# A change to a kernel

A Trainium2 kernel in Tile for eight cores. Each change is traced through the code before it is run; then its result is given, and at the end why.

## The inputs

From the reference program:

~~~python
kernel_name = 'mk_adaln_d1_jaxref_r8_93625d'
~~~

The reference program's inputs, by name, type and shape, before any split over the cores:

~~~text
L0_attn_x: bfloat16 [4, 512, 512]
L0_attn_wq_a: bfloat16 [128, 512]
L0_attn_q_a_ln_w: bfloat16 [128]
L0_attn_wq_b: bfloat16 [4096, 128]
L0_attn_wkv_a: bfloat16 [96, 512]
L0_attn_kv_a_ln_w: bfloat16 [32]
L0_attn_wkv_b: bfloat16 [6144, 32]
L0_attn_wo: bfloat16 [512, 4096]
L0_ffn_w_gate: bfloat16 [1376, 512]
L0_ffn_w_up: bfloat16 [1376, 512]
L0_ffn_w_down: bfloat16 [512, 1376]
L0_c: bfloat16 [4, 512]
L0_wmod: bfloat16 [512, 3072]
~~~

## The kernel

This version passes the check below. Lines that stand in the diff are not repeated here, as marked.

~~~python
import contextlib
import math
import ml_dtypes
import numpy as np
import concourse.bass as bass
import concourse.tile as tile
from concourse import mybir
BF = mybir.dt.bfloat16
F32 = mybir.dt.float32
F16 = mybir.dt.float16
ALU = mybir.AluOpType
AF = mybir.ActivationFunctionType
AX = mybir.AxisListType
P = 128
NCORES = 8
GROUPS = [list(range(8))]
BATCH = ("core_a", "core_b")
ALL = ("core_a", "core_b", "hbm")
SCALE = 128 ** -0.5 * (0.1 * math.log(128.0) + 1.0) ** 2
NEG = -1e30
NI = 1376
IC = 172
def input_shard_spec():
    return {
        "L0_attn_x": (BATCH, None, None),
        "L0_c": (BATCH, None),
        "L0_attn_wq_b": (ALL, None),
        "L0_attn_wkv_b": (ALL, None),
        "L0_attn_wo": (None, ALL),
        "L0_ffn_w_gate": (ALL, None),
        "L0_ffn_w_up": (ALL, None),
        "L0_ffn_w_down": (ALL, None),
    }
def _slots(p):
    return [3 - p, p, 1 - p, 2 - 2 * p]
def _tables():
    dim, base, factor = 64, 10000.0, 128.0
    def corr(r):
        return dim * math.log(1024 / (r * 2 * math.pi)) / (2 * math.log(base))
    low = max(math.floor(corr(32.0)), 0)
    high = min(math.ceil(corr(1.0)), dim - 1)
    hi = high + 0.001 if low == high else float(high)
    ramp = np.clip((np.arange(dim // 2, dtype=np.float32) - low) / (hi - low), 0.0, 1.0)
    keep = 1.0 - ramp
    extra = 1.0 / base ** (np.arange(0, dim, 2, dtype=np.float32) / dim)
    inv = extra / factor * (1.0 - keep) + extra * keep
    f = np.outer(np.arange(512, dtype=np.float32), inv)
    cos, sin = np.cos(f).astype(np.float32), np.sin(f).astype(np.float32)
    tk = np.zeros((2, P, 4, 2, 32), np.float32)
    tq = np.zeros((2, P, 2, 2, 256), np.float32)
    for p in range(2):
        for s, t in enumerate(_slots(p)):
            tk[p, :, s, 0] = cos[t * P:(t + 1) * P]
            tk[p, :, s, 1] = sin[t * P:(t + 1) * P]
            if s < 2:
                c = np.repeat(cos[t * P:(t + 1) * P].T, 4, axis=0)
                d = np.repeat(sin[t * P:(t + 1) * P].T, 4, axis=0)
                for j in range(2):
                    tq[p, :, 0, j, s * P:(s + 1) * P] = c
                    tq[p, :, 1, j, s * P:(s + 1) * P] = d
    cst = np.zeros((P, 448), np.float32)
    cst[:, 0:128] = np.eye(P)
    q, k = np.arange(P)[:, None], np.arange(P)[None, :]
    cst[:, 128:256] = np.where(k <= q, 0.0, NEG)
    cst[:, 320:448] = np.where(k <= q, 0.0, NEG).T
    for i in range(32):
        cst[64 + 2 * i, 256 + i] = 1.0
        cst[64 + 2 * i + 1, 256 + 32 + i] = 1.0
    bf = ml_dtypes.bfloat16
    return (tk.reshape(2 * P, 256), tq.astype(np.float16).reshape(2 * P, 1024), cst.astype(bf),
            np.eye(P, dtype=np.float16))
def kernel(tc: tile.TileContext, ins: dict, outs: list) -> None:
    nc = tc.nc
    out = outs[0]
    x, c, wmod = ins["L0_attn_x"], ins["L0_c"], ins["L0_wmod"]
    wqa, wkva = ins["L0_attn_wq_a"], ins["L0_attn_wkv_a"]
    wqb, wkvb, wo = ins["L0_attn_wq_b"], ins["L0_attn_wkv_b"], ins["L0_attn_wo"]
    wg, wu, wd = ins["L0_ffn_w_gate"], ins["L0_ffn_w_up"], ins["L0_ffn_w_down"]
    tk_np, tq_np, cst_np, idh_np = _tables()
    tk_d = nc.inline_tensor(tk_np, name="tabk")
    tq_d = nc.inline_tensor(tq_np, name="tabq")
    cst_d = nc.inline_tensor(cst_np, name="tabc")
    idh_d = nc.inline_tensor(idh_np, name="tabi")
    par = nc.partition_id() % 2
    with contextlib.ExitStack() as ctx:
        wp = ctx.enter_context(tc.sbuf_pool(name="w", bufs=1))
        work = ctx.enter_context(tc.sbuf_pool(name="work", bufs=3))
        pmm = ctx.enter_context(tc.psum_pool(name="pmm", bufs=3))
        pst = ctx.enter_context(tc.psum_pool(name="pst", bufs=3))
        pac = ctx.enter_context(tc.psum_pool(name="pac", bufs=2))
        def mm(shape, dt=F32):
            return pmm.tile(shape, dt, tag="mm", name="mm")
        def st(shape, dt=F32):
            return pst.tile(shape, dt, tag="st", name="st")
        def ac(shape, dt=F32):
            return pac.tile(shape, dt, tag="acc", name="acc")
        def W(shape, dt, name):
            return wp.tile(shape, dt, name=name)
        xs = W([P, 4, 512], BF, "xs")
        cst = W([P, 448], BF, "cst")
        idh = W([P, P], F16, "idh")
# ... lines 102 to 108 stand in the diff
            nc.sync.dma_start(out=wmt[i][:], in_=wmv[:, :, 512 * i:512 * i + 512])
        wmv = wmod[:, :].rearrange("(k p) n -> p k n", p=P)
        wq_sb = W([P, 4, 128], BF, "wq_sb")
        wk_sb = W([64, 4, 32], BF, "wk_sb")
        wv_sb = W([P, 4, 32], BF, "wv_sb")
        kvb = wkvb[:, :].rearrange("(h d) r -> d h r", d=192)
        tk = W([P, 4, 64], F32, "tk")
        tq = W([P, 2, 512], F16, "tq")
        qlwB = W([P, P], BF, "qlwB")
        kvw = W([P, 32], BF, "kvw")
        wo_sb = W([P, 4, 512], BF, "wo_sb")
# ... lines 120 to 153 stand in the diff
        wcat = W([P, 3, 32, 4], F16, "wcat")
        ps = mm([P, 4, 32])
        ps2 = mm([P, 2, 4, 32])
        for h in range(4):
            nc.tensor.matmul(ps[:, h, :], wq_sb[0:64, h, :], wk_sb[:, h, :], start=True, stop=True)
        for h in range(4):
            nc.tensor.matmul(ps2[:, :, h, :], wq_sb[64:128, h, :], cst[64:128, 256:320], start=True, stop=True)
        nc.scalar.copy(wcat[:, 0].rearrange("p r h -> p h r"), ps[:])
        nc.vector.tensor_copy(wcat[:, 1:3].rearrange("p j r h -> p j h r"), ps2[:])
        wq_all = W([P, 8, 384], F16, "wq_all")
        with tc.collective(replica_groups=GROUPS, shared_outs=[wq_all[:]], sems=1) as cc:
            inc = cc.remote_dma_broadcast_einops(wq_all[:], wcat[:].rearrange("p j r h -> p (j r h)"), remote_sem=cc.sems[0], repeat="R p f -> S p R f")
            cc.wait_inc(cc.sems[0], inc, acquire=[wq_all[:]])
        wT = W([P, 4, 224], BF, "wT")
        ps = mm([P, 4, 96], BF)
        for k in range(4):
            nc.tensor.transpose(ps[:, k, :], wqkv[0:96, 1, P * k:P * (k + 1)], ident[0:96, 0:96])
        nc.scalar.copy(wT[:, :, 0:96], ps[:])
        ps = mm([P, 4, 128], BF)
        for k in range(4):
            nc.tensor.transpose(ps[:, k, :], wqkv[:, 0, P * k:P * (k + 1)], ident)
        nc.scalar.copy(wT[:, :, 96:224], ps[:])
        mv = W([P, 4, 2], F32, "mv")
        xT = W([P, 4, 512], BF, "xT")
        for s in range(4):
            bs = work.tile([P, 6], F32, tag="bs", name="bs")
            nc.vector.bn_stats(bs[:], xs[:, s, :])
            nc.vector.bn_aggr(mv[:, s, :], bs[:])
            ps = mm([P, 4, P], BF)
            for k in range(4):
                nc.tensor.transpose(ps[:, k, :], xs[:, s, P * k:P * (k + 1)], ident)
            nc.scalar.copy(xT[:, :, P * s:P * (s + 1)], ps[:])
        v5 = W([P, 4], F32, "v5")
        nc.vector.tensor_scalar(v5[:], mv[:, :, 1], 1e-5, None, ALU.add)
        ep = W([P, 4], F32, "ep")
# ... lines 189 to 199 stand in the diff
        for s in range(4):
            nc.tensor.transpose(ps[:, s, :], stt[:, s, :], idh[:])
        nc.vector.tensor_copy(augT[:], ps[:])
        e = W([P, 4], F32, "silu_e")
        nc.scalar.activation(e[:], cT[:], AF.Exp, scale=-1.0)
        nc.vector.tensor_scalar(e[:], e[:], 1.0, None, ALU.add)
        nc.vector.reciprocal(e[:], e[:])
        nc.vector.tensor_tensor(e[:], cT[:], e[:], ALU.mult)
        scH = W([P, 2, 4], BF, "scH")
        nc.vector.tensor_copy(scH[:, 0], e[:])
        nc.vector.tensor_tensor(scH[:, 1], e[:], scH[:, 0], ALU.subtract)
        def modcol(i):
            ps = mm([P, 4])
            for m in range(4):
                for k in range(8):
                    nc.tensor.matmul(ps[:, m:m + 1], wmt[i][:, k % 4, P * m:P * (m + 1)], scH[:, k // 4, k % 4:k % 4 + 1],
                                     start=(k == 0), stop=(k == 7))
            return ps
        ca = W([P, 4], F32, "ca")
        sca = W([P, 4, 2], F16, "sca")
        ps = modcol(1)
        nc.vector.tensor_scalar(ca[:], ps[:], 1.0, None, ALU.add)
        nc.vector.tensor_scalar(sca[:, :, 0], ca[:], -1.0, None, ALU.mult)
        ps = modcol(0)
        nc.vector.tensor_copy(sca[:, :, 1], ps[:])
        wS = W([P, 4, 224], F16, "wS")
        for k in range(4):
            nc.vector.tensor_scalar(wS[:, k, :], wT[:, k, :], ca[:, k:k + 1], None, ALU.mult)
        augW = W([2, 224], F16, "augW")
        ps = mm([2, 224])
        for k in range(4):
            nc.tensor.matmul(ps[:], sca[:, k, :], wT[:, k, :], start=(k == 0), stop=(k == 3))
        nc.vector.tensor_copy(augW[:], ps[:])
        psq = st([P, 2, P])
        psk = st([P, 4, 96])
        def latent(dst, s, lo, hi):
            for k in range(4):
                nc.tensor.matmul(dst, xT[:, k, P * s:P * (s + 1)], wS[:, k, lo:hi], start=(k == 0), stop=False)
            nc.tensor.matmul(dst, augT[:, s, :], augW[:, lo:hi], start=False, stop=True)
        for s in range(2):
            latent(psq[:, s, :], s, 96, 224)
        for s in range(4):
            latent(psk[:, s, :], s, 0, 96)
        rr = W([P, 6], F32, "rr")
        junk = W([P, 2, P], F32, "junk")
        ss = W([P, 6], F32, "ss")
# ... lines 246 to 253 stand in the diff
        for s in range(2):
            nc.vector.scalar_tensor_tensor(qn[:, s, :], psq[:, s, :], rr[:, s:s + 1], qlwB[:], ALU.mult, ALU.mult)
            nc.tensor.transpose(ps[:, s, :], qn[:, s, :], idh[:])
        nc.vector.tensor_copy(qlT[:], ps[:].rearrange("p a b -> p (a b)"))
        Q = wp.tile([P, 32, 256], F16, tag="Qo", name="Q")
        def qproj(g):
# ... lines 260 to 269 stand in the diff
            v = work.tile([P, 2, 256], F16, tag="v", name="v")
# ... lines 271 to 287 stand in the diff
        nc.gpsimd.memset(kcat[:, :, 96:97], 1.0)
        tkv = tk[:].rearrange("p s (a f) -> p s a f", a=2)
        kpe = psk[:, :, 32:96].rearrange("p s (f t) -> p s f t", t=2)
        ra = W([P, 4, 4, 32], F32, "ra")
        nc.vector.tensor_tensor(ra[:, 0], kpe[:, :, :, 0], tkv[:, :, 0, :], ALU.mult)
        nc.vector.tensor_tensor(ra[:, 1], kpe[:, :, :, 1], tkv[:, :, 1, :], ALU.mult)
        nc.vector.tensor_tensor(ra[:, 2], kpe[:, :, :, 1], tkv[:, :, 0, :], ALU.mult)
        nc.vector.tensor_tensor(ra[:, 3], kpe[:, :, :, 0], tkv[:, :, 1, :], ALU.mult)
        nc.vector.tensor_tensor(kcat[:, :, 32:64], ra[:, 0], ra[:, 1], ALU.subtract)
        nc.vector.tensor_tensor(kcat[:, :, 64:96], ra[:, 2], ra[:, 3], ALU.add)
        for s in range(4):
            nc.vector.scalar_tensor_tensor(kvaug[:, s, 0:32], psk[:, s, 0:32], rr[:, 2 + s:3 + s], kvw[:], ALU.mult, ALU.mult)
        nc.vector.tensor_copy(kcat[:, :, 0:32], kvaug[:, :, 0:32])
        KT = W([97, 4, P], F16, "KT")
        ps = mm([97, 4, P], F16)
        for s in range(4):
            nc.tensor.transpose(ps[:, s, :], kcat[:, s, :], idh[:])
        nc.scalar.copy(KT[:], ps[:])
# ... lines 306 to 358 stand in the diff
            for h in range(4):
                nc.tensor.matmul(acc[:, h, bass.ds(par, 1), :], e3[:, h, :], kvaug[:, 3, :], start=True, stop=False, skip_group_check=True)
                nc.tensor.matmul(acc[:, h, 0, :], e0[:, h, :], kvaug[:, 0, :], start=False, stop=False, skip_group_check=True)
                nc.tensor.matmul(acc[:, h, 0, :], e1[:, h, 0, :], kvaug[:, 1, :], start=False, stop=False, skip_group_check=True)
                nc.tensor.matmul(acc[:, h, 0, :], e2[:, h, :], kvaug[:, 2, :], start=False, stop=False, skip_group_check=True)
                nc.tensor.matmul(acc[:, h, 1, :], e1[:, h, 1, :], kvaug[:, 1, :], start=False, stop=True, skip_group_check=True)
            av = acc[:].rearrange("p h t r -> p t h r")
# ... lines 366 to 371 stand in the diff
            nc.scalar.copy(OT[:, g, :], pt[:].rearrange("p a b -> p (a b)"))
        asum = W([P, 4], F32, "asum")
        aall = W([P, 8, 4], F32, "aall")
        scl = W([P, 4], F32, "scl")
        thr = W([P, 2, 4], F32, "thr")
        s3 = W([P, 1], F32, "s3")
        wvo_all = W([P, 8, 512], F16, "wvo_all")
        tgu = W([P, 2, 4, IC], BF, "tgu")
        td = W([P, 11, 64], BF, "td")
        gu_all = W([P, 2, 4, 8, IC], BF, "gu_all")
        d_all = W([P, 8, 704], BF, "d_all")
        def prep_sums():
            nc.gpsimd.memset(asum[:], 0.0)
            jk = one.tile([86, NI], BF, tag="g1", name="jk")
            nc.scalar.activation(jk[:, 0:1024], wgu[:, 0].rearrange("p a n -> p (a n)"), AF.Abs, accum_out=asum[0:86, 0:1])
            nc.scalar.activation(jk[:, 0:1024], wgu[:, 1].rearrange("p a n -> p (a n)"), AF.Abs, accum_out=asum[0:86, 1:2])
            nc.scalar.activation(jk[0:64, :], wd_sb[:], AF.Abs, accum_out=asum[0:64, 2:3])
            with tc.collective(replica_groups=GROUPS, shared_outs=[aall[:]], sems=1, stream="a") as cc:
                inc = cc.remote_dma_broadcast_einops(aall[:], asum[:], remote_sem=cc.sems[0], repeat="R p f -> S p R f")
                cc.wait_inc(cc.sems[0], inc, acquire=[aall[:]])
        def prep_thr():
            ps = ac([P, 8, 4])
            nc.tensor.matmul(ps[:].rearrange("p a b -> p (a b)"), ones32[:], aall[:].rearrange("p a b -> p (a b)"), start=True, stop=True)
            nc.vector.tensor_reduce(scl[:], ps[:].rearrange("p a b -> p b a"), AX.X, ALU.add)
            nc.vector.tensor_scalar(scl[:], scl[:], 1.0 / (NI * 512), None, ALU.mult)
            nc.vector.tensor_scalar(thr[:, 0], scl[:], 1e-5, 0.5, ALU.add, ALU.mult)
            nc.vector.tensor_scalar(thr[:, 1], thr[:, 0], -1.0, None, ALU.mult)
# ... lines 399 to 411 stand in the diff
                    for a in range(2):
                        nc.tensor.transpose(ps[:, k, 86 * a:86 * a + 86], qt[:, 512 * a + P * k:512 * a + P * (k + 1)], ident[0:86, 0:86])
                nc.scalar.copy(tgu[:, i], ps[:])
            else:
                ps = ac([P, 11, 64], BF)
                for k in range(11):
                    m = min(P, NI - P * k)
                    nc.tensor.transpose(ps[0:m, k, :], qt[0:64, P * k:P * k + m], ident[0:64, 0:64])
                nc.gpsimd.memset(td[:, 10, :], 0.0)
                nc.scalar.copy(td[:, 0:10, :], ps[:, 0:10, :])
                nc.scalar.copy(td[0:96, 10, :], ps[0:96, 10, :])
        def prep_gather():
            for i in range(2):
                with tc.collective(replica_groups=GROUPS, shared_outs=[gu_all[:, i]], sems=1, stream=f"g{i}") as cc:
                    inc = cc.remote_dma_broadcast_einops(gu_all[:, i], tgu[:, i], remote_sem=cc.sems[0], repeat="R p b i -> S p b R i")
                    cc.wait_inc(cc.sems[0], inc, acquire=[gu_all[:, i]])
            with tc.collective(replica_groups=GROUPS, shared_outs=[d_all[:]], sems=1, stream="d") as cc:
                inc = cc.remote_dma_broadcast_einops(d_all[:], td[:].rearrange("p a b -> p (a b)"), remote_sem=cc.sems[0], repeat="R p f -> S p R f")
                cc.wait_inc(cc.sems[0], inc, acquire=[d_all[:]])
        def prep_wvo():
            woT = W([P, 4, 512], BF, "woT")
            for h in range(4):
                ps = ac([P, 4, P], BF)
                for b in range(4):
                    nc.tensor.transpose(ps[:, b, :], wo_sb[:, b, P * h:P * (h + 1)], ident)
                nc.scalar.copy(woT[:, h, :], ps[:].rearrange("p a b -> p (a b)"))
            wvo = W([P, 512], F16, "wvo")
            ps = ac([P, 512])
            for h in range(4):
                nc.tensor.matmul(ps[32 * h:32 * h + 32, :], wv_sb[:, h, :], woT[:, h, :], start=True, stop=True)
            nc.scalar.copy(wvo[:], ps[:])
# ... lines 443 to 504 stand in the diff
            for k in range(4):
                nc.tensor.transpose(ps[:, k, :], xn2[:, P * k:P * (k + 1)], idh[:])
            for k in range(4):
                if k % 2:
                    nc.scalar.activation(h2T[:, k, t * P:t * P + P], ps[:, k, :], AF.Identity, bias=sb_[:, k:k + 1], scale=cb[:, k:k + 1])
                else:
                    nc.vector.tensor_scalar(h2T[:, k, t * P:t * P + P], ps[:, k, :], cb[:, k:k + 1], sb_[:, k:k + 1], ALU.mult, ALU.add)
        inter = W([P, 2, 12, P], BF, "inter")
        guf = [gu_all[:, i].rearrange("p b r i -> p b (r i)") for i in range(2)]
        dv = d_all[:].rearrange("p r (k o) -> p k r o", o=64)
        ob = W([P, 2, 512], BF, "ob")
        oall = wp.tile([P, 2, 8, 512], BF, tag="Qo", name="oall")
        def gateup(t):
            T = slice(t * P, t * P + P)
            for i in range(6):
                ps = st([P, 2, 2, P])
                n = P if i < 5 else 96
                cs = 2 if i < 5 else 1
                for a in range(cs):
                    c0 = P * (2 * i + a)
                    for j in range(2):
                        for k in range(4):
                            nc.tensor.matmul(ps[0:n, j, a, :], guf[j][:, k, c0:c0 + n], h2T[:, k, T], start=(k == 0), stop=(k == 3))
                gs = work.tile([P, 2, P], BF, tag="gs", name="gs")
                nc.scalar.copy(gs[0:n, 0:cs], ps[0:n, 0, 0:cs])
                nc.vector.tensor_tensor(inter[0:n, t, 2 * i:2 * i + cs, :], ps[0:n, 1, 0:cs], gs[0:n, 0:cs], ALU.mult)
        def down(t):
            ps = mm([P, 8, 64])
            for i in range(11):
                n = min(P, NI - P * i)
                nc.tensor.matmul(ps[:], inter[0:n, t, i, :], dv[0:n, i], start=(i == 0), stop=(i == 10))
            tmp = work.tile([P, 512], F32, tag="tmp", name="tmp")
            nc.vector.tensor_tensor(tmp[:], ps[:].rearrange("p a b -> p (a b)"), gbs[:], ALU.mult)
            nc.vector.tensor_tensor(ob[:, t, :], tmp[:], x1[:, t, :], ALU.add)
        def send(t):
            with tc.collective(replica_groups=GROUPS, shared_outs=[oall[:, t]], sems=1, stream=f"o{t}") as cc:
                inc = cc.remote_dma_broadcast_einops(oall[:, t], ob[:, t], remote_sem=cc.sems[0], repeat="R p f -> S p R f")
                cc.wait_inc(cc.sems[0], inc, acquire=[oall[:, t]])
            ov = oall[:, t].rearrange("p (b q) d -> p b q d", q=2)
            for q in range(2):
                T = _slots(q)[t]
                eng = nc.sync if q == 0 else nc.scalar
                eng.dma_start(out=out[:, T * P:(T + 1) * P, :].rearrange("b p d -> p b d"), in_=ov[:, :, q, :])
        gateup(0)
        down(0)
        send(0)
        gateup(1)
        down(1)
        send(1)
~~~

## The check

Each version is built for the chip and then run in the instruction-level simulator with its race detector on. The run must end, and the outputs must be finite and agree with the reference within bounds. A version can fail by a data race, a semaphore race, a deadlock, NaN or inf, wrong values, a read of memory that it has not written, or a refusal by the build. The simulator fills memory that was never written with NaN and refuses most reads of bytes that still belong to an earlier tile. Tile gives a tile its slot at its first write; tiles of one tag take their slots in the order in which the code first writes them, while other ready work may be reordered; a deadlock over slots is found when the kernel is built. The race detector takes semaphore waits and drains, with what follows from them, as order. Queue order serves between TensorE's matmuls and transposes, except in the row-tile case below; on another engine it does not order a compute instruction's write after an earlier compute instruction's read, whatever the distance. It also counts as data races, when nothing orders them, two engines on one PSUM bank and 32-partition quadrant, reads included; two matmuls from different row tiles of one tiling mode into one bank and quadrant; and two Pool instructions in which different Q7 cores both read or both write the same 16 partitions, the cores being counted from each operand's start partition. A wait on an engine's compute instruction covers its earlier compute instructions. Most reads of SBUF or PSUM bytes last written under another tensor's name are refused, padding included.

## Change 1, to the kernel above

~~~diff
--- before.py
+++ after.py
@@ -102,7 +102,7 @@
         wqkv = W([P, 2, 512], BF, "wqkv")
         cT = W([P, 4], BF, "cT")
         wmt = {}
-        wmp = ctx.enter_context(tc.sbuf_pool(name="wmp", bufs=3))
+        wmp = ctx.enter_context(tc.sbuf_pool(name="wmp", bufs=4))
         one = ctx.enter_context(tc.sbuf_pool(name="one", bufs=1))
         def load_wm(i):
             wmt[i] = wmp.tile([P, 4, 512], BF, tag="wm", name="wm")
@@ -120,34 +120,38 @@
         wgu = W([86, 2, 2, 512], BF, "wgu")
         wd_sb = W([64, NI], BF, "wd_sb")
         offs = [(3 - par), par, (1 - par), (2 - par * 2)]
+        nc.scalar.dma_start(out=cT[:], in_=c[0, :].rearrange("(k p) -> p k", p=P))
+        nc.sync.dma_start(out=xs[:, 0, :], in_=x[0, bass.ds(offs[0] * P, P), :])
         nc.scalar.dma_start(out=cst[:], in_=cst_d[:, :])
-        for s in range(4):
+        for s in range(1, 4):
             nc.sync.dma_start(out=xs[:, s, :], in_=x[0, bass.ds(offs[s] * P, P), :])
+        load_wm(1)
+        load_wm(0)
         nc.scalar.dma_start(out=wqkv[:, 0, :], in_=wqa[:, :])
         nc.scalar.dma_start(out=wqkv[0:96, 1, :], in_=wkva[:, :])
-        nc.scalar.dma_start(out=cT[:], in_=c[0, :].rearrange("(k p) -> p k", p=P))
         nc.gpsimd.dma_start(out=wq_sb[:], in_=wqb[:, :].rearrange("(h d) q -> d h q", d=P))
         nc.gpsimd.dma_start(out=wk_sb[:], in_=kvb[0:64])
-        load_wm(1)
-        load_wm(0)
         nc.gpsimd.dma_start(out=idh[:], in_=idh_d[:, :])
         nc.gpsimd.dma_start(out=qlwB[:], in_=ins["L0_attn_q_a_ln_w"][:].rearrange("(o r) -> o r", o=1).broadcast_to([P, P]))
         nc.gpsimd.dma_start(out=kvw[:], in_=ins["L0_attn_kv_a_ln_w"][:].rearrange("(o r) -> o r", o=1).broadcast_to([P, 32]))
+        nc.sync.dma_start(out=tq[:].rearrange("p a b -> p (a b)"), in_=tq_d[bass.ds(par * P, P), :])
         nc.sync.dma_start(out=tk[:].rearrange("p a b -> p (a b)"), in_=tk_d[bass.ds(par * P, P), :])
-        nc.sync.dma_start(out=tq[:].rearrange("p a b -> p (a b)"), in_=tq_d[bass.ds(par * P, P), :])
-        nc.scalar.dma_start(out=wgu[:, 0], in_=wg[:, :].rearrange("(a p) n -> p a n", p=86))
-        nc.scalar.dma_start(out=wgu[:, 1], in_=wu[:, :].rearrange("(a p) n -> p a n", p=86))
-        nc.scalar.dma_start(out=wd_sb[:], in_=wd[:, :])
-        nc.scalar.dma_start(out=wv_sb[:], in_=kvb[64:192])
-        nc.scalar.dma_start(out=wo_sb[:], in_=wo[:, :].rearrange("(b p) n -> p b n", p=P))
+        nc.sync.dma_start(out=wgu[:, 0], in_=wg[:, :].rearrange("(a p) n -> p a n", p=86))
+        nc.sync.dma_start(out=wgu[:, 1], in_=wu[:, :].rearrange("(a p) n -> p a n", p=86))
+        nc.sync.dma_start(out=wd_sb[:], in_=wd[:, :])
         load_wm(2)
+        nc.sync.dma_start(out=wv_sb[:], in_=kvb[64:192])
+        nc.sync.dma_start(out=wo_sb[:], in_=wo[:, :].rearrange("(b p) n -> p b n", p=P))
+        warm = W([P, 1], F32, "warm")
+        nc.vector.memset(warm[:], 0.0)
+        nc.scalar.activation(warm[:], warm[:], AF.Exp)
         ident = cst[:, 0:128]
         maskn = cst[:, 128:256]
         maskT = cst[:, 320:448]
         ones32 = W([P, P], F32, "ones32")
         nc.gpsimd.memset(ones32[:], 1.0)
-        eps5 = W([P, 1], F32, "eps5")
-        nc.gpsimd.memset(eps5[:], 1e-5)
+        ones16 = W([P, P], F16, "ones16")
+        nc.gpsimd.memset(ones16[:], 1.0)
         nmx = [W([P, P], F16, f"nmx{i}") for i in range(2)]
         for t in nmx:
             nc.gpsimd.memset(t[:], 0.0)
@@ -189,11 +193,9 @@
         nc.vector.tensor_scalar(ep[:], v5[:], 1e-6, None, ALU.mult)
         stt = W([P, 4, 2], F16, "stt")
         nc.vector.tensor_copy(stt[:, :, 0], mv[:, :, 0])
-        lnv = W([P, 4], F32, "lnv")
-        nc.scalar.activation(lnv[:], v5[:], AF.Ln)
-        nc.scalar.activation(stt[:, :, 1], lnv[:], AF.Exp, scale=0.5)
+        nc.gpsimd.tensor_scalar(stt[:, :, 1], mv[:, :, 1], 1e-5, 0.5, ALU.add, ALU.pow)
         r1 = W([P, 4], F32, "r1")
-        nc.scalar.activation(r1[:], lnv[:], AF.Exp, scale=-0.5)
+        nc.gpsimd.tensor_scalar(r1[:], mv[:, :, 1], 1e-5, -0.5, ALU.add, ALU.pow)
         nc.vector.tensor_tensor(tk[:], tk[:], r1[:].unsqueeze(2).to_broadcast([P, 4, 64]), ALU.mult)
         augT = W([2, 4, P], F16, "augT")
         ps = mm([2, 4, P], F16)
@@ -246,8 +248,7 @@
         for s in range(2):
             nc.scalar.activation(junk[:, s], psq[:, s, :], AF.Square, accum_out=ss[:, s:s + 1])
         nc.vector.scalar_tensor_tensor(rr[:, 0:2], ss[:, 0:2], 1.0 / 128, ep[:, 0:2], ALU.mult, ALU.add)
-        nc.scalar.activation(rr[:, 0:2], rr[:, 0:2], AF.Ln)
-        nc.scalar.activation(rr[:, 0:2], rr[:, 0:2], AF.Exp, scale=-0.5)
+        nc.gpsimd.tensor_scalar(rr[:, 0:2], rr[:, 0:2], -0.5, None, ALU.pow)
         qn = W([P, 2, P], F16, "qn")
         qlT = W([P, 256], F16, "qlT")
         ps = mm([P, 2, P], F16)
@@ -260,10 +261,10 @@
             p1 = mm([P, 2, 256])
             for j in range(2):
                 nc.tensor.matmul(p1[:, j, :], wq_all[:, g, P * (j + 1):P * (j + 2)], qlT[:], start=True, stop=True)
+            ab = work.tile([P, 3, 256], F16, tag="ab", name="ab")
+            nc.scalar.copy(ab[:, 0:2], p1[:])
             p2 = mm([P, 256])
             nc.tensor.matmul(p2[:], wq_all[:, g, 0:P], qlT[:], start=True, stop=True)
-            ab = work.tile([P, 3, 256], F16, tag="ab", name="ab")
-            nc.scalar.copy(ab[:, 0:2], p1[:])
             nc.scalar.copy(ab[:, 2], p2[:])
             nc.sync.dma_start(out=Q[0:32, 4 * g:4 * g + 4, :], in_=ab[:, 2, :])
             u = work.tile([P, 2, 256], F16, tag="u", name="u")
@@ -271,17 +272,15 @@
             nc.vector.tensor_tensor(u[:].rearrange("p a b -> p (a b)"), ab[:, 0:2].rearrange("p a b -> p (a b)"), tq[:, 0, :], ALU.mult)
             nc.vector.tensor_tensor(v[:].rearrange("p a b -> p (a b)"), ab[:, 0:2].rearrange("p a b -> p (a b)"), tq[:, 1, :], ALU.mult)
             rp = work.tile([P, 2, 256], F16, tag="rp", name="rp")
-            eng = nc.vector if g < 2 else nc.gpsimd
-            eng.tensor_tensor(rp[:, 0], u[:, 0], v[:, 1], ALU.subtract)
-            eng.tensor_tensor(rp[:, 1], u[:, 1], v[:, 0], ALU.add)
-            for j in range(2):
-                nc.sync.dma_start(out=Q[32 * (j + 1):32 * (j + 2), 4 * g:4 * g + 4, :], in_=rp[:, j, :])
+            nc.vector.tensor_tensor(rp[:, 0], u[:, 0], v[:, 1], ALU.subtract)
+            nc.sync.dma_start(out=Q[32:64, 4 * g:4 * g + 4, :], in_=rp[:, 0, :])
+            nc.vector.tensor_tensor(rp[:, 1], u[:, 1], v[:, 0], ALU.add)
+            nc.sync.dma_start(out=Q[64:96, 4 * g:4 * g + 4, :], in_=rp[:, 1, :])
         qproj(0)
         nc.scalar.activation(junk[:].rearrange("p a b -> p (a b)")[:, 0:128].rearrange("p (s r) -> p s r", r=32), psk[:, :, 0:32], AF.Square)
         nc.vector.tensor_reduce(ss[:, 2:6], junk[:].rearrange("p a b -> p (a b)")[:, 0:128].rearrange("p (s r) -> p s r", r=32), AX.X, ALU.add)
         nc.vector.scalar_tensor_tensor(rr[:, 2:6], ss[:, 2:6], 1.0 / 32, ep[:], ALU.mult, ALU.add)
-        nc.scalar.activation(rr[:, 2:6], rr[:, 2:6], AF.Ln)
-        nc.scalar.activation(rr[:, 2:6], rr[:, 2:6], AF.Exp, scale=-0.5)
+        nc.gpsimd.tensor_scalar(rr[:, 2:6], rr[:, 2:6], -0.5, None, ALU.pow)
         kvaug = W([P, 4, 33], F16, "kvaug")
         kcat = W([P, 4, 97], F16, "kcat")
         nc.gpsimd.memset(kvaug[:, :, 32:33], 1.0)
@@ -306,53 +305,61 @@
         O = W([P, 2, 32, 32], F16, "O")
         OT = W([P, 8, 256], F16, "OT")
         held = {}
-        def maxp(g):
+        def s_items(g):
             nm = nmx[g % 2]
             nv = nm[:, 0:8].rearrange("p (h t) -> p h t", t=2)
-            for h in range(4):
+            def one_head(h):
                 ps = mm([P, 384])
                 H = 4 * g + h
                 nc.tensor.matmul(ps[:], Q[0:96, H, 0:P], KT[0:96, 0:3, :].rearrange("p a b -> p (a b)"), start=True, stop=False, skip_group_check=True)
                 nc.tensor.matmul(ps[:, 0:P], ident, maskn, start=False, stop=True, skip_group_check=True)
                 nc.vector.tensor_reduce(nv[:, h, 0:1], ps[:], AX.X, ALU.max, negate=True)
-            ps = mm([P, 4, P])
-            for h in range(4):
-                nc.tensor.matmul(ps[:, h, :], Q[0:96, 4 * g + h, P:256], KT[0:96, 1, :], start=(h == 0), stop=False, skip_group_check=True)
-            nc.tensor.matmul(ps[:], ident, maskn.unsqueeze(1).to_broadcast([P, 4, P]), start=False, stop=True, skip_group_check=True)
-            nc.vector.tensor_reduce(nv[:, :, 1], ps[:], AX.X, ALU.max, negate=True)
-            ps = mm([P, 4, P])
-            for h in range(4):
-                nc.tensor.matmul(ps[:, h, :], Q[0:96, 4 * g + h, bass.ds(par * P, P)], KT[0:96, 3, :], start=True, stop=True, skip_group_check=True)
-            mw = work.tile([P, 4, 1], F16, tag="mw", name="mw")
-            nc.vector.tensor_reduce(mw[:, :, 0], ps[:], AX.X, ALU.max, negate=True)
-            nc.vector.tensor_tensor(nv[:, :, bass.ds(par, 1)], nv[:, :, bass.ds(par, 1)], mw[:], ALU.min)
-            pt = mm([P, P], F16)
-            nc.tensor.transpose(pt[:], nm[:], idh[:])
+            def second():
+                ps = mm([P, 4, P])
+                for h in range(4):
+                    nc.tensor.matmul(ps[:, h, :], Q[0:96, 4 * g + h, P:256], KT[0:96, 1, :], start=(h == 0), stop=False, skip_group_check=True)
+                nc.tensor.matmul(ps[:], ident, maskn.unsqueeze(1).to_broadcast([P, 4, P]), start=False, stop=True, skip_group_check=True)
+                nc.vector.tensor_reduce(nv[:, :, 1], ps[:], AX.X, ALU.max, negate=True)
+            def last():
+                ps = mm([P, 4, P])
+                for h in range(4):
+                    nc.tensor.matmul(ps[:, h, :], Q[0:96, 4 * g + h, bass.ds(par * P, P)], KT[0:96, 3, :], start=True, stop=True, skip_group_check=True)
+                mw = work.tile([P, 4, 1], F16, tag="mw", name="mw")
+                nc.vector.tensor_reduce(mw[:, :, 0], ps[:], AX.X, ALU.max, negate=True)
+                nc.vector.tensor_tensor(nv[:, :, bass.ds(par, 1)], nv[:, :, bass.ds(par, 1)], mw[:], ALU.min)
+            return [lambda h=h: one_head(h) for h in range(4)] + [second, last]
+        def nm_row(g):
+            pt = ac([P, P], F16)
+            nc.tensor.transpose(pt[:], nmx[g % 2][:], idh[:])
             nT = work.tile([8, P], F16, tag="nT", name="nT")
-            nc.vector.tensor_copy(nT[:], pt[0:8, :])
+            nc.scalar.copy(nT[:], pt[0:8, :])
             nc.sync.dma_start(out=Q[96:97, 4 * g:4 * g + 4, :], in_=nT[:])
-        def expp(g):
+        def e_items(g):
             G = slice(4 * g, 4 * g + 4)
-            p = st([P, 512])
-            nc.tensor.matmul(p[:], KT[:, 0, :], Q[0:97, G, 0:P], start=True, stop=False)
-            nc.tensor.matmul(p[:], ident, maskT.unsqueeze(1).to_broadcast([P, 4, P]), start=False, stop=True)
             e0 = work.tile([P, 4, P], F16, tag="e0", name="e0")
-            nc.scalar.activation(e0[:].rearrange("p a b -> p (a b)"), p[:], AF.Exp, scale=SCALE)
-            p = st([P, 512])
-            nc.tensor.matmul(p[:], KT[:, 2, :], Q[0:97, G, 0:P], start=True, stop=True)
+            e1 = work.tile([P, 4, 2, P], F16, tag="e1", name="e1")
             e2 = work.tile([P, 4, P], F16, tag="e2", name="e2")
-            nc.scalar.activation(e2[:].rearrange("p a b -> p (a b)"), p[:], AF.Exp, scale=SCALE)
-            e1 = work.tile([P, 4, 2, P], F16, tag="e1", name="e1")
-            for j in range(2):
+            e3 = work.tile([P, 4, P], F16, tag="e3", name="e3")
+            held[g] = (e0, e1, e2, e3)
+            def diag():
+                p = st([P, 512])
+                nc.tensor.matmul(p[:], KT[:, 0, :], Q[0:97, G, 0:P], start=True, stop=False)
+                nc.tensor.matmul(p[:], ident, maskT.unsqueeze(1).to_broadcast([P, 4, P]), start=False, stop=True)
+                nc.scalar.activation(e0[:].rearrange("p a b -> p (a b)"), p[:], AF.Exp, scale=SCALE)
+            def full():
+                p = st([P, 512])
+                nc.tensor.matmul(p[:], KT[:, 2, :], Q[0:97, G, 0:P], start=True, stop=True)
+                nc.scalar.activation(e2[:].rearrange("p a b -> p (a b)"), p[:], AF.Exp, scale=SCALE)
+            def both(j):
                 p = st([P, 512])
                 nc.tensor.matmul(p[:], KT[:, 1, :], Q[0:97, 4 * g + 2 * j:4 * g + 2 * j + 2, :], start=True, stop=False)
                 nc.tensor.matmul(p[:].rearrange("p (h t q) -> p h t q", h=2, t=2)[:, :, 1, :], ident, maskT.unsqueeze(1).to_broadcast([P, 2, P]), start=False, stop=True)
                 nc.scalar.activation(e1[:, 2 * j:2 * j + 2].rearrange("p a b c -> p (a b c)"), p[:], AF.Exp, scale=SCALE)
-            p = st([P, 512])
-            nc.tensor.matmul(p[:], KT[:, 3, :], Q[0:97, G, bass.ds(par * P, P)], start=True, stop=True)
-            e3 = work.tile([P, 4, P], F16, tag="e3", name="e3")
-            nc.scalar.activation(e3[:].rearrange("p a b -> p (a b)"), p[:], AF.Exp, scale=SCALE)
-            held[g] = (e0, e1, e2, e3)
+            def last():
+                p = st([P, 512])
+                nc.tensor.matmul(p[:], KT[:, 3, :], Q[0:97, G, bass.ds(par * P, P)], start=True, stop=True)
+                nc.scalar.activation(e3[:].rearrange("p a b -> p (a b)"), p[:], AF.Exp, scale=SCALE)
+            return [diag, full, lambda: both(0), lambda: both(1), last]
         def avp(g):
             e0, e1, e2, e3 = held.pop(g)
             acc = ac([P, 4, 2, 33])
@@ -366,6 +373,7 @@
             rec = work.tile([P, 2, 4, 1], F32, tag="rec", name="rec")
             nc.vector.reciprocal(rec[:], av[:, :, :, 32:33])
             nc.vector.tensor_tensor(O[:, :, 4 * g:4 * g + 4, :], av[:, :, :, 0:32], rec[:].to_broadcast([P, 2, 4, 32]), ALU.mult)
+        def o_t(g):
             pt = ac([P, 2, P], F16)
             for t in range(2):
                 nc.tensor.transpose(pt[:, t, :], O[:, t, 4 * g:4 * g + 4, :].rearrange("p a b -> p (a b)"), idh[:])
@@ -399,13 +407,18 @@
             nc.vector.tensor_tensor(s3[:], scl[:, 0:1], scl[:, 1:2], ALU.mult)
             nc.vector.tensor_tensor(s3[:], s3[:], scl[:, 2:3], ALU.mult)
             nc.vector.tensor_scalar(s3[:], s3[:], -1.0, None, ALU.mult)
+        qts = {}
         def prep_quant(i):
             n, f = (86, 1024) if i < 2 else (64, NI)
             src = wgu[:, i].rearrange("p a n -> p (a n)") if i < 2 else wd_sb[:]
-            qt = one.tile([86, NI], BF, tag="qt", name="qt")
+            qt = W([86, NI], BF, f"qt{i}")
             g1 = one.tile([86, NI], BF, tag="g1", name="g1")
-            nc.vector.tensor_scalar(g1[0:n, 0:f], src, thr[0:n, 0, i:i + 1], None, ALU.is_gt)
-            nc.vector.scalar_tensor_tensor(qt[0:n, 0:f], src, thr[0:n, 1, i:i + 1], g1[0:n, 0:f], ALU.is_lt, ALU.subtract)
+            nc.gpsimd.tensor_scalar(g1[0:n, 0:f], src, thr[0:n, 0, i:i + 1], None, ALU.is_gt)
+            nc.gpsimd.tensor_scalar(qt[0:n, 0:f], src, thr[0:n, 1, i:i + 1], None, ALU.is_lt)
+            nc.gpsimd.tensor_tensor(qt[0:n, 0:f], qt[0:n, 0:f], g1[0:n, 0:f], ALU.subtract)
+            qts[i] = qt
+        def prep_qT(i):
+            qt = qts[i]
             if i < 2:
                 ps = ac([P, 4, IC], BF)
                 for k in range(4):
@@ -443,62 +456,77 @@
             with tc.collective(replica_groups=GROUPS, shared_outs=[wvo_all[:]], sems=1, stream="v") as cc:
                 inc = cc.remote_dma_broadcast_einops(wvo_all[:], wvo[:], remote_sem=cc.sems[0], repeat="R p f -> S p R f")
                 cc.wait_inc(cc.sems[0], inc, acquire=[wvo_all[:]])
-        scB = W([P, 2, 4, P], BF, "scB")
-        def modrow(i, dst):
-            ps = ac([P, 512])
-            for k in range(8):
-                nc.tensor.matmul(ps[:], scB[:, k // 4, k % 4, :], wmt[i][:, k % 4, :], start=(k == 0), stop=(k == 7))
-            t = work.tile([P, 512], F32, tag="tmp", name="tmp")
-            m = one.tile([P, 512], F32, tag="tm2", name="tm2")
-            nc.scalar.copy(t[:], ps[:])
-            nc.gpsimd.tensor_scalar(m[:], t[:], 0.0, 0.5, ALU.is_ge, ALU.subtract)
-            nc.gpsimd.tensor_scalar(m[:], m[:], 2.0, None, ALU.mult)
-            nc.gpsimd.tensor_tensor(t[:], t[:], m[:], ALU.mult)
-            nc.gpsimd.tensor_scalar(t[:], t[:], 0.25, None, ALU.max)
-            nc.gpsimd.tensor_tensor(dst[:], t[:], m[:], ALU.mult)
-        ga = W([P, 512], F32, "ga")
+        ga16 = W([P, 512], F16, "ga16")
         gbs = W([P, 512], F32, "gbs")
         sb_ = W([P, 4], F32, "sb")
         cb = W([P, 4], F32, "cb")
-        def prep_mod():
-            nc.gpsimd.tensor_copy(scB[:], scH[:].unsqueeze(3).to_broadcast([P, 2, 4, P]))
-            modrow(2, ga)
-            load_wm(5)
+        def gate(i, dst):
+            ps = modcol(i)
+            ab = work.tile([P, 4], F32, tag="gab", name="gab")
+            m = work.tile([P, 4], F32, tag="gm", name="gm")
+            nc.vector.tensor_scalar(ab[:], ps[:], 0.25, None, ALU.abs_max)
+            nc.vector.tensor_scalar(m[:], ps[:], 0.0, 2.0, ALU.is_ge, ALU.mult)
+            nc.vector.scalar_tensor_tensor(ab[:], m[:], -1.0, ab[:], ALU.add, ALU.mult)
+            ps = ac([P, 512])
+            for k in range(4):
+                dg = work.tile([P, P], F16, tag="dg", name="dg")
+                nc.gpsimd.tensor_scalar(dg[:], idh[:], ab[:, k:k + 1], None, ALU.mult)
+                nc.tensor.matmul(ps[:, P * k:P * (k + 1)], ones16[:], dg[:], start=(k == 0), stop=(k == 3), skip_group_check=True)
+            nc.scalar.copy(dst[:], ps[:])
+        def prep_sc():
             nc.vector.tensor_copy(sb_[:], modcol(3)[:])
             nc.vector.tensor_scalar(cb[:], modcol(4)[:], 1.0, None, ALU.add)
-            modrow(5, gbs)
-        fill = {0: [prep_sums], 1: [prep_thr, lambda: prep_quant(0)], 2: [lambda: prep_quant(1)], 3: [lambda: prep_quant(2), prep_gather],
-                4: [prep_wvo], 5: [prep_mod]}
+        def fold_ga():
+            for g in range(8):
+                nc.gpsimd.tensor_tensor(wvo_all[:, g, :], wvo_all[:, g, :], ga16[:], ALU.mult)
+        def scale_gb():
+            nc.gpsimd.tensor_scalar(gbs[:], gbs[:], s3[:], None, ALU.mult)
+        x1 = W([P, 2, 512], F32, "x1")
+        pwo = []
+        def wo_part(lo, hi):
+            if not pwo:
+                pwo.extend([mm([P, 512]), mm([P, 512])])
+            for t in range(2):
+                for g in range(lo, hi):
+                    nc.tensor.matmul(pwo[t][:], OT[:, g, t * P:t * P + P], wvo_all[:, g, :], start=(g == 0), stop=(g == 7))
+        fill = {0: [prep_sums, prep_wvo], 1: [lambda: gate(2, ga16), prep_thr],
+                2: [lambda: prep_quant(0), lambda: prep_quant(1), lambda: prep_quant(2)],
+                3: [prep_sc], 4: [lambda: gate(5, gbs), lambda: prep_qT(0)],
+                5: [lambda: prep_qT(1), lambda: prep_qT(2), prep_gather, fold_ga, scale_gb],
+                8: [lambda: wo_part(0, 5)], 9: [lambda: wo_part(5, 7)], 10: [lambda: wo_part(7, 8)]}
         qproj(1)
         load_wm(3)
         load_wm(4)
-        for g in range(9):
-            if g < 8:
-                maxp(g)
-            if g + 2 < 8:
-                qproj(g + 2)
-            if g >= 1:
-                expp(g - 1)
-                avp(g - 1)
-            for f in fill.get(g, []):
-                f()
-        x1 = W([P, 2, 512], F32, "x1")
+        load_wm(5)
+        with tc.manual_schedule(engines={mybir.EngineType.PE, mybir.EngineType.Pool}):
+            for g in range(11):
+                S = s_items(g) if g < 8 else []
+                E = e_items(g - 2) if 0 <= g - 2 < 8 else []
+                order = S[0:2]
+                if 0 <= g - 1 < 8:
+                    order.append(lambda: nm_row(g - 1))
+                order += E[0:1]
+                if 0 <= g - 3 < 8:
+                    order.append(lambda: avp(g - 3))
+                order += S[2:3] + E[1:2] + S[3:4] + E[2:3]
+                if g + 2 < 8:
+                    order.append(lambda: qproj(g + 2))
+                order += S[4:5] + E[3:4]
+                if 0 <= g - 3 < 8:
+                    order.append(lambda: o_t(g - 3))
+                order += S[5:6] + E[4:5]
+                order += fill.get(g, [])
+                for f in order:
+                    f()
         h2T = W([P, 4, 256], F16, "h2T")
-        nc.gpsimd.tensor_scalar(gbs[:], gbs[:], s3[:], None, ALU.mult)
         for t in range(2):
-            ps = mm([P, 512])
-            for g in range(8):
-                nc.tensor.matmul(ps[:], OT[:, g, t * P:t * P + P], wvo_all[:, g, :], start=(g == 0), stop=(g == 7))
-            tmp = work.tile([P, 512], F32, tag="tmp", name="tmp")
-            nc.vector.tensor_tensor(tmp[:], ps[:], ga[:], ALU.mult)
-            nc.vector.tensor_tensor(x1[:, t, :], tmp[:], xs[:, t, :], ALU.add)
+            nc.vector.tensor_tensor(x1[:, t, :], pwo[t][:], xs[:, t, :], ALU.add)
             bs = work.tile([P, 6], F32, tag="bs", name="bs")
             m2 = work.tile([P, 2], F32, tag="m2", name="m2")
             nc.vector.bn_stats(bs[:], x1[:, t, :])
             nc.vector.bn_aggr(m2[:], bs[:])
             rs = work.tile([P, 1], F32, tag="rs", name="rs")
-            nc.scalar.activation(rs[:], m2[:, 1:2], AF.Ln, bias=eps5[:])
-            nc.scalar.activation(rs[:], rs[:], AF.Exp, scale=-0.5)
+            nc.gpsimd.tensor_scalar(rs[:], m2[:, 1:2], 1e-5, -0.5, ALU.add, ALU.pow)
             xn2 = work.tile([P, 512], F16, tag="xn2", name="xn2")
             nc.vector.tensor_scalar(xn2[:], x1[:, t, :], m2[:, 0:1], rs[:], ALU.subtract, ALU.mult)
             ps = mm([P, 4, P], F16)
~~~

### Trace

1. The diff, in order.
 - `wmp` goes from 3 to 4 bufs of tag "wm".
 - Loads are reordered and partly moved from scalar to sync. `warm` and `ones16` are added, `eps5` is removed.
 - The Ln/Exp pairs for `stt`, `r1`, `rr` and later `rs` become `nc.gpsimd.tensor_scalar(... ALU.pow)`.
 - In `qproj`, the copy of `p1` moves ahead of `p2`, and both `rp` halves go to vector.
 - `maxp`/`expp` are split into `s_items`, `nm_row` and `e_items`. `nm_row` takes its bank from tag "acc", and `o_t` is cut out of `avp`.
 - `prep_quant` moves to Pool with `qt0..qt2`; the transposes become `prep_qT`.
 - `modrow` becomes `gate`, built from `modcol` plus diagonal matmuls. `fold_ga` multiplies `wvo_all` by `ga16`. `wo_part` holds two "mm" banks.
 - The loop runs 11 trips under `tc.manual_schedule` for PE and Pool.

2. Weight slots. The loads come in the order 1, 0, 2, 3, 4, 5. With four slots, 1, 0, 2 and 3 fill them. Load 4 takes the slot of `wmt[1]` and load 5 that of `wmt[0]`. Those are read only by `modcol(1)` and `modcol(0)`, both written well above the loop. Every reader of 2 to 5 (`gate(2, ...)`, `prep_sc`, `gate(5, ...)`) comes after its load, and none is displaced later.

3. Does SBUF still hold? Growth: 4096 (wm) + 5504 (two more qt) + 256 (ones16) + 768 (dg, three bufs) and about 200 for small tiles. Gone: 2048 (`scB`), 2048 (`tm2`), 1024 (`ga` to `ga16`). Net is about 5.7 KB. Large tiles in bytes per partition: the wm pool 16384, Q/oall 16384, gu_all 22016, d_all 11264, wvo_all 8192, wq_all 6144, inter 6144, qt 8256, g1 2752. The remaining named tiles come to about 70,000. The work pool is about 14,080 × 3 = 42,240. The sum is near 209,800. The Trainium skill gives about 208 KiB usable, 212,992 bytes. It fits by roughly 3 KB; the margin is thin, and padding of small tiles leaves some doubt.

4. PSUM is 3 + 3 + 2 = 8 banks, as before. The largest new use is `ac([P, 512])` in F32, 2048 bytes, one bank.

5. Are the Pool operands legal? `mv`, `rr`, `m2`, `idh`, `ab`, `wgu`, `wd_sb`, `thr`, `wvo_all`, `ga16`, `gbs` and `s3` are all SBUF. `gate` reads the PSUM `ps` only with `nc.vector` and `nc.scalar`. All new Pool operands start at partition 0, so core k stays on its own 16 partitions in each instruction. The pow forms compute (var + 1e-5)^0.5 and ^-0.5, which are what `lnv` gave. `rr` holds ss/n + ep before the power. `rs` receives 1e-5 as an immediate, replacing `eps5`.

6. Is nmx overwritten too soon? Trip g writes `nmx[g % 2]` through `S`, then `nm_row(g - 1)` reads the other buffer. Trip 1: S writes nmx1, `nm_row(0)` reads nmx0. Trip 2: S writes nmx0, after that read in the code, and the dependence is on one tile, so the tracker orders it. Trip 8: S is empty and `nm_row(7)` reads nmx1. Columns past 8 keep the memset zero.

7. Do the lambdas see the right g? They are made and called inside the same trip, so `nm_row(g - 1)` has its own g. `one_head` binds h by default argument, and `both(0)`/`both(1)` are constants.

8. Data flow over trips. `e_items(g - 2)` at g = 2 needs row 96 of group 0, sent by `nm_row(0)` at g = 1. `avp(g - 3)` at g = 3 pops `held[0]`, set at g = 2. At g = 10, `avp(7)` pops what g = 9 set. `qproj(g + 2)` at g = 0 makes group 2; groups 0 and 1 precede the loop, and group 7 comes at g = 5, ahead of its use at g = 7. Each e tag has at most two live tiles against three bufs.

9. Can in-order PE lock over slots? Tag "acc", 2 bufs: `nm_row` pt is freed by one scalar copy; `acc` by the two vector ops; `o_t` pt by the copy to `OT`; none waits for a later PE instruction. In `gate`, the bank is written by four matmuls, each needing its `dg`. The fourth `dg` takes the slot of the first once matmul 0 has read it, and matmul 0 needs only `dg` 0, so it moves. Tag "mm", 3 bufs: `wo_part` pins two from g = 8, when S, qproj and modcol have ended; after the loop `ps = mm(...)` uses the third, and the `x1` adds free the two.

10. Can Pool order lock against PE? Pool: asum memset, gather "a", gather "v", dg of gate 2, quant 0 to 2, dg of gate 5, td memset, the three gathers, fold, scale. PE needs `aall` in `prep_thr` at g = 1, after its `prep_wvo` at g = 0. Gather "v" needs `wvo`, which PE makes before anything that needs dg. Quant needs `thr`, from PE at g = 1. Every edge points back, identically on all cores. Each stream name stands alone with its own `sems=1`. How the unseen scheduler treats a collective inside the block is not printed.

11. Gate values. `modcol(i)` puts column 128m + p at `ps[p, m]`. Then `ab` = max(|v|, 0.25), `m` = 2 or 0, and (m − 1)·ab is the signed result, as `modrow` gave. `ones16` times diag(ab[:, k]) broadcasts each value over partitions. Only k = 0 starts the group. By the Trainium skill's PSUM page, that clears the bank's bits, and later matmuls on other columns overwrite where the bit is clear. So all 512 columns are right. F16 rounds near 5e-4, finer than the BF16 around it.

12. Fold. `wvo_all` times `ga16` at g = 5, after gate 2 (g = 1) and the acquire at g = 0; the sole remote write to it is past. `wo_part(0, 5)` at g = 8 reads folded weights and OT 0 to 4, with `o_t(5)` already done that trip; g = 9 reads 5 and 6 after `o_t(6)`; g = 10 reads 7 after `o_t(7)`. Each bank starts once at g = 0 and stops at 7. `x1` then drops the `ga` product, which matches.

13. Quant. is_lt(−thr) minus is_gt(thr) equals the former fused form. `qt` columns 0 to 1023 or rows 0 to 63 are written, exactly those transposed. `gbs` is scaled by s3 once, after gate 5, and first read in `down(0)`. `warm` is memset before its Exp.

14. Weighing: no certain fault remains. The riskiest new access is the in-place `fold_ga` on `wvo_all` between a remote gather and PE reads. `cc.wait_inc(..., acquire=[wvo_all[:]])` and the tile's tracked dependences close it. Residual risks are the manual order meeting a slot cycle at build and the thin SBUF margin. The forecast is a pass.

Verdict before the run: it passes the check (chance of passing: 75 in 100).

### Result

The version was refused by the build.

~~~text
AssertionError: tensor_scalar on nc.gpsimd: op0=add and op1=pow must each be one of bypass, add, subtract, mult, max, min, is_equal, is_gt, is_ge, is_le, is_lt, the Pool engine's TENSOR_SCALAR op set (neuron-cc: NCC_IXCG966 "Instruction engine check failed (Pool)"; a bit-vector op pair is a Vector-engine-only form there, NCC_IBIR766). not_equal and the bit-vector ops run on nc.vector.tensor_scalar; divide, pow, mod and abs_max on neither engine's tensor_scalar
~~~

## Trying a fix

The message rejects `tensor_scalar` on `nc.gpsimd` with `op0=add`, `op1=pow`. The first printed line with that pair writes `stt[:, :, 1]`; `r1` and `rs` repeat it. Both `rr` updates use pow as op0, which the same list excludes. The message also bars abs_max on either engine's tensor_scalar, so the `nc.vector` line in `gate` would be refused next. Step 5 checked memory and arithmetic, not the op set. A repair needs both roots from permitted instructions. Only these lines return to ScalarE Ln and Exp; for `rs`, a vector add supplies 1e-5 without restoring `eps5`. In `gate`, `m` is 2 or 0, so (m - 1) times the value gives its magnitude; max with 0.25 and the existing second sign product finish it.

~~~diff
--- before.py
+++ after.py
@@ -194,7 +194,9 @@
         stt = W([P, 4, 2], F16, "stt")
         nc.vector.tensor_copy(stt[:, :, 0], mv[:, :, 0])
-        nc.gpsimd.tensor_scalar(stt[:, :, 1], mv[:, :, 1], 1e-5, 0.5, ALU.add, ALU.pow)
+        lnv = W([P, 4], F32, "lnv")
+        nc.scalar.activation(lnv[:], v5[:], AF.Ln)
+        nc.scalar.activation(stt[:, :, 1], lnv[:], AF.Exp, scale=0.5)
         r1 = W([P, 4], F32, "r1")
-        nc.gpsimd.tensor_scalar(r1[:], mv[:, :, 1], 1e-5, -0.5, ALU.add, ALU.pow)
+        nc.scalar.activation(r1[:], lnv[:], AF.Exp, scale=-0.5)
         nc.vector.tensor_tensor(tk[:], tk[:], r1[:].unsqueeze(2).to_broadcast([P, 4, 64]), ALU.mult)
         augT = W([2, 4, P], F16, "augT")
@@ -249,5 +251,6 @@
             nc.scalar.activation(junk[:, s], psq[:, s, :], AF.Square, accum_out=ss[:, s:s + 1])
         nc.vector.scalar_tensor_tensor(rr[:, 0:2], ss[:, 0:2], 1.0 / 128, ep[:, 0:2], ALU.mult, ALU.add)
-        nc.gpsimd.tensor_scalar(rr[:, 0:2], rr[:, 0:2], -0.5, None, ALU.pow)
+        nc.scalar.activation(rr[:, 0:2], rr[:, 0:2], AF.Ln)
+        nc.scalar.activation(rr[:, 0:2], rr[:, 0:2], AF.Exp, scale=-0.5)
         qn = W([P, 2, P], F16, "qn")
         qlT = W([P, 256], F16, "qlT")
@@ -281,5 +284,6 @@
         nc.vector.tensor_reduce(ss[:, 2:6], junk[:].rearrange("p a b -> p (a b)")[:, 0:128].rearrange("p (s r) -> p s r", r=32), AX.X, ALU.add)
         nc.vector.scalar_tensor_tensor(rr[:, 2:6], ss[:, 2:6], 1.0 / 32, ep[:], ALU.mult, ALU.add)
-        nc.gpsimd.tensor_scalar(rr[:, 2:6], rr[:, 2:6], -0.5, None, ALU.pow)
+        nc.scalar.activation(rr[:, 2:6], rr[:, 2:6], AF.Ln)
+        nc.scalar.activation(rr[:, 2:6], rr[:, 2:6], AF.Exp, scale=-0.5)
         kvaug = W([P, 4, 33], F16, "kvaug")
         kcat = W([P, 4, 97], F16, "kcat")
@@ -465,6 +469,7 @@
             ab = work.tile([P, 4], F32, tag="gab", name="gab")
             m = work.tile([P, 4], F32, tag="gm", name="gm")
-            nc.vector.tensor_scalar(ab[:], ps[:], 0.25, None, ALU.abs_max)
             nc.vector.tensor_scalar(m[:], ps[:], 0.0, 2.0, ALU.is_ge, ALU.mult)
+            nc.vector.scalar_tensor_tensor(ab[:], m[:], -1.0, ps[:], ALU.add, ALU.mult)
+            nc.vector.tensor_scalar(ab[:], ab[:], 0.25, None, ALU.max)
             nc.vector.scalar_tensor_tensor(ab[:], m[:], -1.0, ab[:], ALU.add, ALU.mult)
             ps = ac([P, 512])
@@ -527,5 +532,7 @@
             nc.vector.bn_aggr(m2[:], bs[:])
             rs = work.tile([P, 1], F32, tag="rs", name="rs")
-            nc.gpsimd.tensor_scalar(rs[:], m2[:, 1:2], 1e-5, -0.5, ALU.add, ALU.pow)
+            nc.vector.tensor_scalar(rs[:], m2[:, 1:2], 1e-5, None, ALU.add)
+            nc.scalar.activation(rs[:], rs[:], AF.Ln)
+            nc.scalar.activation(rs[:], rs[:], AF.Exp, scale=-0.5)
             xn2 = work.tile([P, 512], F16, tag="xn2", name="xn2")
             nc.vector.tensor_scalar(xn2[:], x1[:, t, :], m2[:, 0:1], rs[:], ALU.subtract, ALU.mult)
~~~

No printed tensor_scalar then uses pow or abs_max, and the values follow the earlier formulas. `lnv` adds 16 bytes per partition before padding, small beside the roughly 3 KB margin in step 3. Each new vector instruction in `gate` has at most one PSUM tensor input. The refusal came before slot planning could be judged, so a slot cycle under `manual_schedule` or a collective ordered badly on Pool may still show. Those hidden risks outweigh the patch's own, but a pass is more likely. Chance of passing: 66 in 100.

The patched version passed the check.

The run confirms that, without `pow` and `abs_max`, the change builds and passes, so the slot, Pool-order and SBUF worries did not come true there. It does not prove any hunk alone, and the patched version was not run on a chip. The patch cures the fault for the check. It gives up the move of the roots off ScalarE; the Pool quantisation, `fold_ga`, `gate` and the manual schedule stay.

## Why change 1 failed

An ALU op is legal only for a given instruction on a given engine; operands in SBUF at partition 0 do not make it so. The rule comes from the build's own assertion, which quotes the compiler's engine check. Before the change, ScalarE took the roots as activation functions, `AF.Ln` then `AF.Exp`, and `modrow` formed its magnitude from comparison, multiplication and maximum, so neither refused op was in use there.

On a chip. The build refuses this version, so no program exists and nothing reaches a chip.

The trace in hindsight. Step 5 went wrong. It asked "Are the Pool operands legal?" and checked memory space, start partition and the mathematics of "The pow forms", but never whether Pool's `tensor_scalar` has that op. Legality of the op was assumed from the legality of the operands. The diff showed the need for a check: every root that it replaces was done with `AF.Ln` and `AF.Exp` on scalar, and the Pool `tensor_scalar` lines in the removed `modrow` use only `is_ge`, `subtract`, `mult` and `max`. No printed line of the kernel before the change uses `pow` on any engine.

Step 11 has the same gap, though its arithmetic holds: it accepted "`ab` = max(|v|, 0.25)" for its value without testing `ALU.abs_max` as an op of the vector `tensor_scalar`. Step 14's "no certain fault remains" fell with these; its remaining worries, a slot cycle and space, were not reported, and the patched version passed with both as they were but for one small tile.

To carry over. When a change moves arithmetic to another engine or brings in an ALU op that no passing line uses with that instruction, check the op against that engine's set for that instruction, as well as the operands' memory and partitions.
